# A change to a kernel

A Trainium2 kernel in raw Bass. Each change is traced through the code before it is run; then its result is given, and at the end why.

## The inputs

From the reference program:

~~~python
kernel_name = 'mk_gnn_preln_d4_gnn_r16_dd09b7'
~~~

The reference program's inputs, by name, type and shape:

~~~text
x: float32 [6250, 128]
src: int32 [106250]
dst: int32 [106250]
edge_type_500: int32 [106250]
L0_gnn_rel_emb: float32 [500, 128]
L0_gnn_W_neighbor: float32 [128, 128]
L0_gnn_loop_weight: float32 [128, 128]
L1_gnn_W_in: float32 [128, 256]
L1_gnn_b_in: float32 [256]
L1_gnn_router_W: float32 [3, 512, 8]
L1_gnn_router_b: float32 [3, 8]
L1_gnn_weak_W: float32 [3, 4, 256, 256]
L1_gnn_weak_b: float32 [3, 4, 256]
L1_gnn_strong_W1: float32 [3, 4, 256, 512]
L1_gnn_strong_b1: float32 [3, 4, 512]
L1_gnn_strong_W2: float32 [3, 4, 512, 256]
L1_gnn_strong_b2: float32 [3, 4, 256]
L1_gnn_conf_W: float32 [3, 256, 1]
L1_gnn_conf_b: float32 [3, 1]
L1_gnn_W_out: float32 [256, 128]
L1_gnn_b_out: float32 [128]
L2_gnn_W1: float32 [128, 128]
L2_gnn_b1: float32 [128]
L2_gnn_W2: float32 [128, 1]
L2_gnn_b2: float32 [1]
L2_gnn_W4: float32 [128, 128]
L2_gnn_b4: float32 [128]
L3_gnn_Wl: float32 [3, 128, 128]
L3_gnn_bl: float32 [3, 128]
L3_gnn_Wr: float32 [3, 128, 128]
~~~

## The kernel

This version passes the check below. Parts that the changes do not touch are left out, as marked.

~~~python
import concourse.bass as bass
from concourse import mybir
from contextlib import ExitStack, contextmanager
N = 6250
E = 106250
D = 128
H = 256
RELS = 500
NE = 8
NW = 4
P = 128
GROUP = 4
# ... lines 13 to 29 left out
BIASES = 2 * NW * H
# ... lines 31 to 36 left out
BLOCKS_PER_CHUNK = NODE_BLOCKS // CHUNKS
HALF_COLS = BLOCKS_PER_CHUNK * P // 2
BATCH = 7
# ... lines 40 to 67 left out
        self.eng, self.sem, self.n = eng, sem, 0
# ... lines 69 to 72 left out
class Results:
    def __init__(self, sem, names):
        self.sem, self.names = sem, names.split()
        assert len(set(self.names)) == len(self.names)
    def at(self, name, i):
        return i * len(self.names) + (len(self.names) + self.names.index(name) + 1)
    def before(self, name, i):
        return i * len(self.names) + (self.names.index(name) + 1)
class Maker:
    def __init__(self, eng, mine, i):
        self.eng, self.mine, self.i, self.next = eng, mine, i, 0
    def done(self, name, ins, wait=False):
        assert self.mine.names[self.next] == name, (self.mine.names[self.next], name)
        self.next += 1
        ins.then_inc(self.mine.sem, 1)
        if wait:
            self.need(self.mine, name)
    def need(self, results, name):
        self.eng.wait_ge(results.sem, results.at(name, self.i))
    def need_before(self, results, name):
        self.eng.wait_ge(results.sem, results.before(name, self.i))
    def apart(self):
        self.eng.nop(nofuse=True)
def gnn_kernel(nc, t, out):
    ctx = ExitStack()
    with ctx:
# ... lines 99 to 114 left out
        rows256 = [dram(f"rows256_{k}", [NPAD, H]) for k in range(2)]
        parts128 = [dram(f"parts128_{k}", [NPAD, PARTS * D], B16) for k in range(2)]
        parts256 = [dram(f"parts256_{k}", [NPAD, PARTS * H], B16) for k in range(2)]
# ... lines 118 to 150 left out
        def setup():
            with ExitStack() as tmp:
                ip = tmp.enter_context(psum("setup_ps", [P, 8, 512]))
                stage = acc[:, :, :].rearrange("p a n -> p (a n)")
                at = [0]
                def part(n, rows=P):
                    at[0] += n
                    return stage[0:rows, at[0] - n:at[0]]
# ... lines 159 to 390 left out
        def edge_pass(table, width, work, rel_emb=None, edge_net=None, prologue=None):
            first_round()
            two = width == H or rel_emb is not None
            n_sums = 2 if (two or edge_net) else 1
            rounds = nc.values_load(more[0:1, 0:1], min_val=0, max_val=NPAD // WIN) + 1
            with ExitStack() as tmp:
# ... lines 397 to 401 left out
                bufs = work.buffers(tmp)
                names = ["idx_ready", "onehot_ready", "tiles_done", "added", "finished", "block_in", "late_in", "block_out",
                         "pe_result", "act_result", "dve_result", "pe_late", "act_late", "dve_late",
                         "small_loaded", "large_loaded", "down_loaded"]
                if rel_emb is not None:
                    iota16 = tmp.enter_context(sbuf("iota16", [P, REL_BLOCKS * P], F16))
                    ones16 = tmp.enter_context(sbuf("ones16", [P, P], B16))
                    type_hot = tmp.enter_context(sbuf("type_hot", [P, HALF, REL_BLOCKS * P], B16))
                    counts = tmp.enter_context(sbuf("counts", [P, 2, REL_BLOCKS, WIN]))
                    counts_ps = tmp.enter_context(psum("counts_ps", [P, 2, 512]))
                    names += ["type_hot_ready", "counted", "counts_ready", "consts_ready"]
                if edge_net:
                    (w2, b2) = edge_net
                    onehot_t = tmp.enter_context(sbuf("onehot_t", [WIN, 2, HALF * P], B16))
                    relb = tmp.enter_context(sbuf("relb", [WIN, 2, HALF * P]))
                    ywin = tmp.enter_context(sbuf("ywin", [WIN, GROUPS, PARTS * D], B16))
                    hidden = tmp.enter_context(sbuf("hidden", [P, GROUP, D]))
                    dot = tmp.enter_context(sbuf("dot", [P, 2, GROUP]))
                    weight = tmp.enter_context(sbuf("weight", [P, 2, GROUP]))
                    onehot_w = tmp.enter_context(sbuf("onehot_w", [P, 2, GROUP, WIN]))
                    zt = tmp.enter_context(psum("zt", [P, 2, GROUP, P]))
                    names += ["rel_loaded0", "rel_loaded1", "z_done", "net_own", "dot_done", "weight_done",
                              "weighted"] + [f"ywin_loaded{g}" for g in range(GROUPS)]
                def programs(block, sems, loop):
                    sem = dict(zip(names, sems))
                    tiles_done, added, finished = sem["tiles_done"], sem["added"], sem["finished"]
                    idx_ready, onehot_ready = sem["idx_ready"], sem["onehot_ready"]
                    work.bind(sem, bufs, loop == "edges")
                    def over(eng, per_tile, per_tile_last=None):
                        def step(i, works, per_tile=per_tile):
                            due = [[w, 0] for w in works]
                            for k in range(RING):
                                per_tile(i, k)
                                for one in due:
                                    while one[1] <= k:
                                        one[1] = next(one[0], RING)
                            for w, _ in due:
                                assert next(w, None) is None, "all of a block's work has its place in the step"
                        def when_due(load):
                            return load if work.LATE and eng is not nc.sync else load()
                        def block_at(i):
                            return eng.value_load(step_block[0:1, bass.ds(i, 1)], min_val=0, max_val=SPARE_BLOCK)
                        if loop == "edges":
                            work.credits(eng)
                            step(0, [])
# ... lines 447 to 453 stand in the diff
                                    pass
                            else:
                                def full_step(i, per_tile):
                                    b = None if eng is nc.tensor else when_due(lambda: block_at(i))
                                    step(i, [work.part(eng, i - 1, b, i * GROUPS + BANKS_FREE)], per_tile)
                                with eng.Fori(1, STEPS - (1 if per_tile_last else 0)) as i:
                                    full_step(i, per_tile)
                                if per_tile_last:
                                    full_step(STEPS - 1, per_tile_last)
                            work.leave(eng, STEPS - 1)
                        else:
                            start = eng.value_load(tail_start[0:1, 0:1], min_val=0, max_val=LAST)
                            work.credits(eng)
                            with eng.Fori(0, LAST + 1 - start) as i:
                                b = nc.s_assert_within(start + i, 0, LAST, skip_runtime_bounds_check_because="i ends at LAST")
                                for _ in work.part(eng, i, when_due(lambda: b), None):
                                    pass
                                if work.LATE:
                                    for _ in work.late_part(eng, i, b):
                                        pass
                    BANKS_FREE = 2
                    @block.gpsimd
                    def _(pool):
                        if loop != "edges":
                            return
                        with pool.Fori(0, STEPS) as i:
                            for k in range(RING):
                                h, c = divmod(k, HALF)
                                if c == 0:
                                    pool.wait_ge(idx_ready, i * 2 + (h + 1))
                                pool.wait_ge(tiles_done, i * RING + (k + 1))
                                pool.nop(nofuse=True)
                                nc.gpsimd.indirect_dma_start(
                                    ring[:, k, :], None, table,
                                    bass.IndirectOffsetOnAxis(ap=idx[:, h, c:c + 1].bitcast(U32), axis=0),
                                ).then_inc(gathered[k], 16)
                    @block.scalar
                    def _(act):
                        def load_rel(i, h):
                            act.wait_ge(onehot_ready, (i - 1) * 2 + (h + 1))
                            load_targets(i, h)
                        def load_targets(i, h):
                            act.dma_start(relb[:, h, :].rearrange("p (g j) -> p g j", j=ROW),
# ... lines 497 to 505 left out
                        def tile(i, k):
# ... lines 507 to 512 left out
                            if rel_emb is not None and q == 0:
# ... lines 514 to 542 left out
                    def _(dve):
# ... lines 544 to 552 left out
                        def type_hots(i, g):
                            if rel_emb is not None:
# ... lines 555 to 602 left out
                        if loop == "edges":
                            dve.sem_inc(added, 2)
                            if rel_emb is not None:
# ... lines 606 to 612 left out
                            if rel_emb is not None:
# ... lines 614 to 625 left out
                    def _(pe):
# ... lines 627 to 664 left out
                        def tile(i, k):
# ... lines 666 to 668 left out
                            if q == 0:
                                pe.wait_ge(added, i * GROUPS + (g + 1))
                                if rel_emb is not None:
                                    count_types(i, g)
                            if rel_emb is None:
                                burst = width == H
# ... lines 675 to 699 left out
                        if loop == "edges":
                            pe.sem_inc(tiles_done, RING)
                            if edge_net:
                                for k in range(GROUP):
                                    hidden_net(0, k)
                        if edge_net:
                            over(pe, net_tile, lambda i, k: net_tile(i, k, ahead=False))
                        else:
                            over(pe, tile)
                with nc.Fori(0, rounds):
                    with phase(nc, bank, *names, pool_dmas=gathered) as (block, sems):
                        programs(block, sems, "edges")
                    next_round()
                with phase(nc, bank, *names) as (block, sems):
                    programs(block, sems, "blocks")
        class Work:
            LATE = False
            def bind(self, sem, bufs, in_pass):
                self.sem, self.b, self.in_pass = sem, bufs, in_pass
                self.pe = Results(sem["pe_result"], self.PE)
                self.act = Results(sem["act_result"], self.ACT)
                self.dve = Results(sem["dve_result"], self.DVE)
                self.pe2 = self.act2 = self.dve2 = None
                if self.LATE:
                    self.pe2 = Results(sem["pe_late"], self.PE_LATE)
                    self.act2 = Results(sem["act_late"], self.ACT_LATE)
                    self.dve2 = Results(sem["dve_late"], self.DVE_LATE)
            def results(self, eng):
                for e, both in ((nc.tensor, (self.pe, self.pe2)), (nc.scalar, (self.act, self.act2)),
                                (nc.vector, (self.dve, self.dve2))):
                    if e is eng:
                        return both
                return (None, None)
            def credits(self, eng):
                for r in self.results(eng):
                    if r is not None and r.names:
                        eng.sem_inc(r.sem, len(r.names))
                if eng is nc.sync:
                    eng.sem_inc(self.sem["finished"], 1)
                    eng.sem_inc(self.sem["block_out"], 16)
            def part(self, eng, i, b, added):
                for e, f in ((nc.tensor, self.on_pe), (nc.scalar, self.on_act), (nc.vector, self.on_dve), (nc.sync, self.on_sp)):
                    if e is eng:
# ... lines 743 to 753 stand in the diff
                m.apart()
                for dst, src in pairs:
                    m.eng.dma_start(dst, src).then_inc(self.sem["block_in"], 16)
            def loaded(self, m, n):
                m.eng.wait_ge(self.sem["block_in"], m.i * (16 * n) + 16 * n)
            def sums_ready(self, m, added):
                if added is not None:
                    m.eng.wait_ge(self.sem["added"], added)
                m.apart()
            def stored(self, m, stores):
                m.apart()
                for dst, src in stores:
                    m.eng.dma_start(dst, src).then_inc(self.sem["block_out"], 16)
            def finish(self, m, n):
                m.eng.wait_ge(self.sem["block_out"], m.i * (16 * n) + (16 * n + 16))
                m.apart()
                m.eng.sem_inc(self.sem["finished"], 1)
            CUT = " cut0 left cut1 cut2"
            def cut_dve(self, m, x, left, cut):
                m.done("cut0", nc.vector.tensor_copy(cut[0], x), wait=True)
                m.done("left", nc.vector.tensor_tensor(left, x, cut[0], ALU.subtract), wait=True)
                m.done("cut1", nc.vector.tensor_copy(cut[1], left), wait=True)
                m.done("cut2", nc.vector.tensor_tensor(cut[2], left, cut[1], ALU.subtract))
            NORM_DVE = "stats meanvar var_eps rstd shift"
            NORM_ACT = "norm_root h_row"
            def norm_dve(self, m, x, s, at):
                m.done("stats", nc.vector.bn_stats(s[:, 0:6], x), wait=True)
                m.eng.nop(nofuse=True)
                m.done("meanvar", nc.vector.bn_aggr(s[:, 6:8], s[:, 0:6]), wait=True)
                m.done("var_eps", nc.vector.tensor_scalar(s[:, 8:9], s[:, 7:8], LN_EPS, None, ALU.add))
                yield at
                m.need(self.act, "norm_root")
                m.done("rstd", nc.vector.reciprocal(s[:, 10:11], s[:, 9:10]), wait=True)
                m.done("shift", nc.vector.scalar_tensor_tensor(out=s[:, 11:12], in0=s[:, 6:7], scalar=-1.0,
                                                               in1=s[:, 10:11], op0=ALU.mult, op1=ALU.mult))
            def norm_act(self, m, x, s, h, at):
                m.need(self.dve, "var_eps")
                m.done("norm_root", nc.scalar.activation(s[:, 9:10], s[:, 8:9], ACT.Sqrt))
                yield at
                m.need(self.dve, "shift")
                m.done("h_row", nc.scalar.activation(h, x, ACT.Relu, bias=s[:, 11:12], scale=s[:, 10:11]))
        def rows_of(table, b, lo=0, hi=None):
            return table[bass.ds(b * P, P), lo:(hi or table.shape[1])]
        class Layer0(Work):
# ... lines 798 to 803 left out
            def buffers(self, tmp):
                s = {n: tmp.enter_context(sbuf(n, [P, w])) for n, w in
                     (("h", D), ("x", D), ("agg", P), ("deg", P), ("ht", P), ("rdeg", P), ("u", D), ("col", 4),
                      ("st", 12), ("h2", D), ("h2t", P), ("row", H), ("left", H))}
                s["cut"] = tmp.enter_context(sbuf("cut", [P, PARTS, H], B16))
# ... lines 809 to 823 left out
            def on_act(self, act, m, i, b, added):
# ... lines 825 to 827 left out
                nc.scalar.copy(s["agg"][:, :], acc[:, 0, blk])
# ... lines 829 to 836 left out
                yield from self.norm_act(m, s["x"][:, :], s["st"], s["h2"][:, :], 8)
# ... lines 838 to 840 left out
            def on_dve(self, dve, m, i, b, added):
# ... lines 842 to 864 left out
                yield from self.norm_dve(m, s["x"][:, :], s["st"], 8)
                yield 11
                m.need(self.pe, "h_win")
                m.done("next_row", nc.vector.tensor_tensor(s["row"][:, :], p["pc"][:, 0:H], self.b_in, ALU.add), wait=True)
                self.cut_dve(m, s["row"][:, :], s["left"][:, :], [s["cut"][:, c, :] for c in range(PARTS)])
            def on_pe(self, pe, m, i, b, added):
# ... lines 871 to 873 left out
                m.done("agg_w", nc.tensor.matmul(p["pb"][:, 0:D], s["agg"][:, :], self.wn, start=True, stop=True))
                m.done("deg_col", nc.tensor.matmul(p["pb"][:, P:P + 1], s["deg"][:, :], mean_col[:, :], start=True,
                                                   stop=True))
                yield 3
                self.loaded(m, 2)
                m.done("h_t", nc.tensor.transpose(p["pa"][:, 0:P], s["h"][:, :], ident[:, :]))
                yield 5
                m.need(self.dve, "h_t_sb")
                m.done("h_wl", nc.tensor.matmul(p["pc"][:, 0:D], s["ht"][:, :], self.wl, start=True, stop=True))
                yield 9
                m.need(self.act, "h_row")
                m.done("h2_t", nc.tensor.transpose(p["pa"][:, 0:P], s["h2"][:, :], ident[:, :]))
                yield 10
                m.need(self.act, "h2_t_sb")
                m.done("h_win", nc.tensor.matmul(p["pc"][:, 0:H], s["h2t"][:, :], self.w_in, start=True, stop=True))
        class Layer1(Work):
            LATE = True
            PE = "h_t weak0 logits weak1 up0 up1 down0 up2 down1 up3"
            ACT = "cleared h_t_sb relu_w0 exps relu_w1 relu0 relu1 relu2 relu3"
            DVE = ("agg logits_sb top topi topf diff neg_conf plus1 recips gate0 gate1 pick0 pick1 gates "
                   "mix0 mix1 mix2 mix3 mix4 mix5")
            PE_LATE = "down2 down3"
            ACT_LATE = ""
            DVE_LATE = "mix6 next_row" + Work.CUT
            PE_LAST = " row_t h_out h2_t h2_w"
            ACT_LAST = "row_t_sb norm_root h_row h2_t_sb"
            DVE_LAST = " x_part new_x " + Work.NORM_DVE + " next_y y_b1" + Work.CUT + " next_h"
            def __init__(self, cur, nxt, w, last=None):
                self.cur, self.nxt, self.w, self.last = cur, nxt, w, last
                if last:
                    self.PE_LATE = self.PE_LATE + self.PE_LAST
                    self.ACT_LATE = self.ACT_LAST
                    self.DVE_LATE = self.DVE_LATE.replace(Work.CUT, "") + self.DVE_LAST
            def buffers(self, tmp):
                s = {n: tmp.enter_context(sbuf(n, sh)) for n, sh in
                     (("h", [P, H]), ("ht", [P, 2, P]), ("agg", [P, 2, P]), ("rdeg", [P, P]), ("lg", [P, NE + 1]),
                      ("top", [P, 8]), ("topf", [P, 2]), ("col", [P, 8]), ("ecol", [P, 2]), ("g1", [P, NE]),
                      ("g2", [P, NE]), ("gate", [P, NE]), ("weak", [P, NW, H]), ("strong", [P, 2, 4, P]),
                      ("row", [P, H]), ("left", [P, H]))}
                s["topi"] = tmp.enter_context(sbuf("topi", [P, 8], U32))
                s["cut"] = tmp.enter_context(sbuf("cut", [P, PARTS * (D if self.last else H)], B16))
                if self.last:
                    s |= {n: tmp.enter_context(sbuf(n, sh)) for n, sh in
                          (("ht2", [P, 2, P]), ("x", [P, D]), ("st", [P, 12]), ("hn", [P, D]), ("hnt", [P, P]), ("u", [P, D]),
# ... lines 918 to 924 stand in the diff
                m.need_before(self.dve, "mix0")
                self.loads(m, [(s["h"][:, :], rows_of(rows256[self.cur], b)), (s["rdeg"][:, :], rdeg_dram[:, bass.ds(b * P, P)])])
                yield RING
            def on_act(self, act, m, i, b, added):
                s, p = self.b
                yield 1
                b = b()
                m.need(self.dve, "agg")
                m.apart()
                for a in range(2):
                    ins = nc.scalar.copy(acc[:, a, bass.ds(b * P, P)], zeros[:, :])
                m.done("cleared", ins)
                yield 2
                m.need(self.pe, "h_t")
                m.done("h_t_sb", nc.scalar.copy(s["ht"][:, :, :], p["route"].rearrange("p (a j) -> p a j", j=P)))
                def relu_weak(q):
                    m.need(self.pe, f"weak{q}")
                    m.need_before(self.dve, f"mix{2 * q + 1}")
                    m.done(f"relu_w{q}", nc.scalar.activation(s["weak"][:, 2 * q:2 * q + 2, :],
                                                              p["hid"][:, q, :].rearrange("p (e f) -> p e f", f=H), ACT.Relu))
                yield 3
                relu_weak(0)
                yield 5
                m.need(self.dve, "neg_conf")
                m.done("exps", nc.scalar.activation(s["ecol"][:, :], s["col"][:, 0:2], ACT.Exp))
                relu_weak(1)
                if self.in_pass:
                    act.wait_ge(self.sem["small_loaded"], self.w["small"])
                for e, at in enumerate((6, 8, 11, 14)):
                    yield at
                    m.need(self.pe, f"up{e}")
                    if e >= 2:
                        m.need(self.pe, f"down{e - 2}")
                    else:
                        m.need_before(self.pe2, f"down{e + 2}")
                    bank_at = (2, 0, 1, 2)[e]
                    for j in range(4):
                        ins = nc.scalar.activation(s["strong"][:, e % 2, j, :], p["hid"][:, bank_at, j * P:(j + 1) * P],
                                                   ACT.Relu, bias=self.w["s1_b"][:, e, j:j + 1])
                    m.done(f"relu{e}", ins)
            def mix(self, m, name, out, expert, e, so_far):
                m.done(name, nc.vector.scalar_tensor_tensor(out=out, in0=expert, scalar=self.b[0]["gate"][:, e:e + 1],
                                                            in1=so_far, op0=ALU.mult, op1=ALU.add), wait=True)
            def on_dve(self, dve, m, i, b, added):
                s, p = self.b
                col, row = s["col"], s["row"][:, :]
                b = b()
                self.sums_ready(m, added)
                self.loaded(m, 2)
                m.need_before(self.pe, "up3")
                m.done("agg", nc.vector.tensor_tensor(s["agg"][:, :, :], acc[:, :, bass.ds(b * P, P)],
                                                      s["rdeg"][:, :].unsqueeze(1).to_broadcast([P, 2, P]), ALU.mult))
                yield 4
                if self.in_pass:
                    dve.wait_ge(self.sem["small_loaded"], self.w["small"])
                m.need(self.pe, "logits")
                lg = s["lg"][:, 0:NE]
                m.done("logits_sb", nc.vector.tensor_tensor(s["lg"][:, :], p["route"][:, 0:NE + 1],
                                                            self.w["router_b"][:, :], ALU.add), wait=True)
                dve.nop(nofuse=True)
                m.done("top", nc.vector.max(s["top"][:, :], lg), wait=True)
                dve.nop(nofuse=True)
                m.done("topi", nc.vector.max_index(s["topi"][:, :], s["top"][:, :], lg), wait=True)
# ... lines 988 to 994 stand in the diff
                m.done("gate0", nc.vector.tensor_tensor(col[:, 6:7], col[:, 4:5], col[:, 5:6], ALU.mult), wait=True)
                m.done("gate1", nc.vector.tensor_tensor(col[:, 7:8], col[:, 6:7], s["ecol"][:, 0:1], ALU.mult), wait=True)
                m.done("pick0", nc.vector.tensor_scalar(s["g1"][:, :], iota_row0[:, 0:NE], s["topf"][:, 0:1], col[:, 6:7],
                                                        ALU.is_equal, ALU.mult))
                m.done("pick1", nc.vector.tensor_scalar(s["g2"][:, :], iota_row0[:, 0:NE], s["topf"][:, 1:2], col[:, 7:8],
                                                        ALU.is_equal, ALU.mult), wait=True)
                m.done("gates", nc.vector.tensor_tensor(s["gate"][:, :], s["g1"][:, :], s["g2"][:, :], ALU.add), wait=True)
                yield 7
                m.need(self.act, "relu_w0")
                if self.last:
                    m.need_before(self.pe2, "row_t")
                else:
                    dve.wait_ge(self.sem["block_out"], i * 32 + 16)
                self.mix(m, "mix0", row, s["weak"][:, 0, :], 0, s["h"][:, :])
                self.mix(m, "mix1", row, s["weak"][:, 1, :], 1, row)
                yield 8
                m.need(self.act, "relu_w1")
                self.mix(m, "mix2", row, s["weak"][:, 2, :], 2, row)
                self.mix(m, "mix3", row, s["weak"][:, 3, :], 3, row)
                yield 10
                m.need(self.pe, "down0")
                self.mix(m, "mix4", row, p["y"][:, 0, 0:H], NW, row)
                yield 13
                m.need(self.pe, "down1")
                self.mix(m, "mix5", row, p["y"][:, 1, 0:H], NW + 1, row)
            def down(self, m, e):
                s, p, w = *self.b, self.w
                y = p["y"][:, e % 2, 0:H]
                nc.tensor.matmul(y, w["ones3"][0:PARTS, :], w["bias"][0:PARTS, NW * H + e * H:NW * H + (e + 1) * H], start=True,
                                 stop=False)
                for k in range(4):
                    ins = nc.tensor.matmul(y, s["strong"][:, e % 2, k, :], w["s2"][:, k, e, :], start=False, stop=(k == 3))
                m.done(f"down{e}", ins)
            def on_pe(self, pe, m, i, b, added):
                s, p = self.b
                w = self.w
                yield 2
# ... lines 1032 to 1040 stand in the diff
                def weak(q):
                    m.need_before(self.act, f"relu{q + 1}")
                    hid = p["hid"][:, q, :]
                    nc.tensor.matmul(hid, w["ones3"][0:PARTS, :], w["bias"][0:PARTS, q * 2 * H:(q + 1) * 2 * H], start=True,
                                     stop=False)
                    for k in range(2):
                        ins = nc.tensor.matmul(hid, s["agg"][:, k, :],
                                               w["weak"][:, k, 2 * q:2 * q + 2, :].rearrange("p e f -> p (e f)"), start=False,
                                               stop=(k == 1))
                    m.done(f"weak{q}", ins)
                def up(e):
                    if e in (0, 3):
                        m.need_before(self.act, "relu3") if e == 0 else m.need(self.act, "relu0")
                    else:
                        m.need(self.act, f"relu_w{e - 1}")
                    bank_at = (2, 0, 1, 2)[e]
                    for j in range(4):
                        for k in range(2):
                            ins = nc.tensor.matmul(p["hid"][:, bank_at, j * P:(j + 1) * P], w["s1"][:, k, e, j * P:(j + 1) * P],
                                                   s["agg"][:, k, :], start=(k == 0), stop=(k == 1))
                    m.done(f"up{e}", ins)
                m.need(self.dve, "agg")
                if self.in_pass:
                    pe.wait_ge(self.sem["large_loaded"], w["large"])
                weak(0)
                yield 3
                m.need(self.act, "h_t_sb")
                cols = [s["ht"][:, k, :] for k in range(2)] + [s["agg"][:, k, :] for k in range(2)]
                for k in range(4):
                    ins = nc.tensor.matmul(p["route"][:, 0:NE + 1], cols[k], w["router"][:, k, :], start=(k == 0),
                                           stop=(k == 3))
                m.done("logits", ins)
                weak(1)
                yield 5
                up(0)
                yield 6
                up(1)
                yield 8
                if self.in_pass:
                    pe.wait_ge(self.sem["down_loaded"], w["down"])
                m.need(self.act, "relu0")
                m.need_before(self.dve2, "mix6")
                self.down(m, 0)
                yield 9
                up(2)
                yield 11
                m.need(self.act, "relu1")
                m.need_before(self.dve2, "next_row")
# ... lines 1089 to 1095 stand in the diff
                self.down(m, 2)
                yield 1
                m.need(self.act, "relu3")
                m.need(self.dve, "mix5")
# ... lines 1100 to 1108 stand in the diff
                yield 6
                m.need(self.act2, "row_t_sb")
                for k in range(2):
# ... lines 1112 to 1121 stand in the diff
                s, _ = self.b
                n = 3 if self.last else 2
                if self.last:
                    sp.wait_ge(self.sem["block_out"], i * (16 * n) + 16)
                    sp.nop(nofuse=True)
                    sp.dma_start(s["x"][:, :], rows_of(x_rows, b)).then_inc(self.sem["late_in"], 16)
                    m.need(self.dve2, "new_x")
                    self.stored(m, [(rows_of(x_rows, b), s["x"][:, :])])
                    m.need(self.dve2, "next_h")
                    self.stored(m, [(rows_of(parts_yb, b), s["cut"][:, :]), (rows_of(rows_yh, b), s["yh"][:, :])])
                else:
                    m.need(self.dve2, "next_row")
                    self.stored(m, [(rows_of(rows256[self.nxt], b), s["row"][:, :])])
                    m.need(self.dve2, "cut2")
                    self.stored(m, [(rows_of(parts256[self.nxt], b), s["cut"][:, :])])
                if not self.in_pass:
                    sp.wait_ge(self.sem["block_out"], i * (16 * n) + (16 * n + 16))
                    sp.nop(nofuse=True)
                yield RING
            def leave(self, eng, blocks):
                if eng is nc.sync:
                    eng.wait_ge(self.sem["block_out"], blocks * (48 if self.last else 32) + 16)
                    eng.nop(nofuse=True)
            def late_act(self, act, m, i, b):
# ... lines 1146 to 1162 stand in the diff
                s, p = self.b
                row = s["row"][:, :]
                yield 1
                m.need(self.pe2, "down2")
                self.mix(m, "mix6", row, p["y"][:, 0, 0:H], NW + 2, row)
                yield 2
                m.need(self.pe2, "down3")
                self.mix(m, "next_row", row, p["y"][:, 1, 0:H], NW + 3, row)
# ... lines 1171 to 1177 stand in the diff
                m.done("new_x", nc.vector.tensor_tensor(s["x"][:, :], s["x"][:, :], s["u"][:, :], ALU.add), wait=True)
                x, st = s["x"][:, :], s["st"]
                m.done("stats", nc.vector.bn_stats(st[:, 0:6], x), wait=True)
# ... lines 1181 to 1192 stand in the diff
                m.done("y_b1", nc.vector.tensor_tensor(s["u"][:, :], p["misc"][:, 0:D], self.last["b1"], ALU.add), wait=True)
                self.cut_dve(m, s["u"][:, :], s["left"][:, 0:D], [s["cut"][:, c * D:(c + 1) * D] for c in range(PARTS)])
                m.done("next_h", nc.vector.tensor_copy(s["yh"][:, D:H], s["hn"][:, :]))
        class Layer2(Work):
            PE = "agg_t w_col h_t h_w4"
            ACT = "sums_in cleared norm_root h_row"
            DVE = "w_sb h_t_sb part0 part1 part2 new_x " + Work.NORM_DVE + Work.CUT
            def __init__(self, w4, b4):
                self.w4, self.b4 = w4, b4
            def buffers(self, tmp):
                s = {n: tmp.enter_context(sbuf(n, [P, w])) for n, w in
                     (("h", D), ("x", D), ("agg", P), ("wsum", P), ("ht", P), ("u", D), ("v", D), ("col", 1),
                      ("st", 12), ("h2", D), ("left", D))}
                s["cut"] = tmp.enter_context(sbuf("cut", [P, PARTS, D], B16))
                p = {n: tmp.enter_context(psum(n, [P, 512])) for n in ("pa", "pb", "pc")}
                return s, p
            def on_sp(self, sp, m, i, b, added):
                s, _ = self.b
                self.loads(m, [(s["h"][:, :], rows_of(rows_yh, b, D, YH)), (s["x"][:, :], rows_of(x_rows, b))])
                m.need(self.dve, "new_x")
                self.stored(m, [(rows_of(x_rows, b), s["x"][:, :])])
                m.need(self.act, "h_row")
                self.stored(m, [(rows_of(rows128[0], b), s["h2"][:, :])])
                m.need(self.dve, "cut2")
                self.stored(m, [(rows_of(parts128[0], b), s["cut"][:, :, :].rearrange("p c d -> p (c d)"))])
                self.finish(m, 3)
                yield RING
            def on_act(self, act, m, i, b, added):
                s, _ = self.b
                blk = bass.ds(b * P, P)
                self.sums_ready(m, added)
                nc.scalar.copy(s["agg"][:, :], acc[:, 0, blk])
                m.done("sums_in", nc.scalar.copy(s["wsum"][0:1, :], acc[0:1, 1, blk]), wait=True)
                m.apart()
                nc.scalar.copy(acc[:, 0, blk], zeros[:, :])
                m.done("cleared", nc.scalar.copy(acc[0:1, 1, blk], zeros[0:1, :]))
                yield 8
                yield from self.norm_act(m, s["x"][:, :], s["st"], s["h2"][:, :], 10)
            def on_dve(self, dve, m, i, b, added):
                s, p = self.b
                yield 2
                m.need(self.pe, "w_col")
                m.done("w_sb", nc.vector.tensor_copy(s["col"][:, :], p["pb"][:, P:P + 1]))
# ... lines 1236 to 1249 left out
                yield from self.norm_dve(m, s["x"][:, :], s["st"], 9)
# ... lines 1251 to 1253 left out
            def on_pe(self, pe, m, i, b, added):
# ... lines 1255 to 1257 left out
                m.done("agg_t", nc.tensor.transpose(p["pb"][:, 0:P], s["agg"][:, :], ident[:, :]))
# ... lines 1259 to 1340 left out
        def count_edges(block_base, column_of, source_of, begin):
# ... lines 1342 to 1349 left out
            with ExitStack() as tmp:
# ... lines 1351 to 1363 left out
                with phase(nc, bank, *names) as (block, sems):
# ... lines 1365 to 1368 left out
                    def _(sp):
                        with sp.Fori(0, CHUNKS) as i:
                            for q in range(batches):
                                sp.wait_ge(localised, i * batches + (q + 1))
                                for n in range(BATCH):
                                    at = sp.value_load(begin[0:1, bass.ds(i * per_turn + (q * BATCH + n), 1)], min_val=0,
                                                       max_val=TCOLS * P - LANES * P)
                                    sp.dma_start(held[:, q, n, :, :], codes[bass.ds(at, LANES * P), :]
# ... lines 1377 to 1518 left out
        def dense_pass(l, w3, bufs):
# ... lines 1520 to 1523 left out
            agg, sq, xt, r, u, left = (bufs[n] for n in ("agg", "sq", "xt", "r", "u", "left"))
# ... lines 1525 to 1530 left out
            def cols_of(b):
                at = b % BLOCKS_PER_CHUNK * P
                return slice(at, at + P)
# ... lines 1534 to 1536 left out
            with ExitStack() as tmp:
                ps = tmp.enter_context(psum("agg_ps", [P, 2, 512]))
                xt_ps, xw_ps, aw_ps, sq_ps = (tmp.enter_context(psum(n, [P, 512])) for n in ("xt_ps", "xw_ps", "aw_ps", "sq_ps"))
                with phase(nc, bank, *names) as (block, sems):
# ... lines 1541 to 1562 left out
                    def _(pe):
# ... lines 1564 to 1578 left out
                        def sums_w(g):
# ... lines 1580 to 1582 left out
                            for j, b in enumerate(blocks_of(g)):
                                nc.tensor.matmul(aw_ps[:, j * D:(j + 1) * D], agg[:, cols_of(b)], w3[:, 0, :], start=True,
# ... lines 1585 to 1612 left out
                    def _(act):
                        for g in range(halves + 1):
                            h = g - 1
                            if g:
                                at = h % 2 * HALF_COLS
                                act.wait_ge(sem["agg_in"], h + 1)
                                nc.scalar.activation(sq[:, at:at + HALF_COLS], agg[:, at:at + HALF_COLS],
# ... lines 1620 to 1648 left out
                    def _(dve):
                        own = Chain(dve, sem["own_s"])
                        for g in range(halves + 1):
# ... lines 1652 to 1695 left out
                            if g < halves:
                                at = g % 2 * HALF_COLS
                                node = g * HALF_COLS
                                dve.wait_ge(sem["multiplied"], UNITS * (g + 1))
                                nc.vector.scalar_tensor_tensor(out=agg[:, at:at + HALF_COLS], in0=ps[:, g % 2, 0:HALF_COLS],
                                                               scalar=counts_hold[:, :], in1=acc[:, 0, node:node + HALF_COLS],
                                                               op0=ALU.mult, op1=ALU.add).then_inc(sem["agg_in"], 1)
        def dense_layers(lay, w3):
# ... lines 1704 to 1716 left out
            for n in ("agg", "sq"):
                bufs[n] = lay.enter_context(sbuf(n, [P, 2 * HALF_COLS]))[:, :]
            bufs["xt"] = lay.enter_context(sbuf("xt", [P, 4 * P]))[:, :]
            for k, n in enumerate(("r", "u", "left")):
                at = 2 * words + k * 4 * D
                bufs[n] = flat[:, at:at + 4 * D].rearrange("p (b d) -> p b d", d=D)
# ... lines 1723 to 1844 left out
        with ExitStack() as lay:
            def weight(name, shape):
                return lay.enter_context(sbuf(name, shape))
            wn, wl, w_in, b_in = (weight("wn", [P, D]), weight("wl", [P, D]), weight("w_in", [P, H]), weight("b_in", [P, H]))
# ... lines 1849 to 1867 left out
        with ExitStack() as lay:
# ... lines 1869 to 1876 left out
            for l in range(3):
                edge_pass(parts256[l % 2], H, Layer1(l % 2, (l + 1) % 2, w, last if l == 2 else None),
                          prologue=load_experts(l, w))
        with ExitStack() as lay:
# ... lines 1881 to 1884 left out
            edge_pass(rows_yh, H, Layer2(w4[:, :], b4[:, :]), edge_net=(w2[:, :], b2[:, :]))
# ... lines 1886 to 1895 left out
def kernel(**inputs):
    import numpy as _np
    import concourse.bacc as _bacc
    from concourse import mybir as _mybir
    from concourse.bass_utils import run_bass_kernel_spmd as _run
# ... lines 1901 to 1909 left out
    return r.results[0]["out_x"][:N]
~~~

## The check

Each version is built for the chip and then run in the instruction-level simulator with its race detector on. The run must end, and the outputs must be finite and agree with the reference within bounds. A version can fail by a data race, a semaphore race, a deadlock, NaN or inf, wrong values, a read of memory that it has not written, or a refusal by the build. The simulator fills memory that was never written with NaN and refuses most reads of bytes that still belong to an earlier tile. The race detector takes semaphore waits and drains, with what follows from them, as order. Queue order serves between TensorE's matmuls and transposes, except in the row-tile case below; on another engine it does not order a compute instruction's write after an earlier compute instruction's read, whatever the distance. It also counts as data races, when nothing orders them, two engines on one PSUM bank and 32-partition quadrant, reads included; two matmuls from different row tiles of one tiling mode into one bank and quadrant; and two Pool instructions in which different Q7 cores both read or both write the same 16 partitions, the cores being counted from each operand's start partition. A wait on an engine's compute instruction covers its earlier compute instructions. Most reads of SBUF or PSUM bytes last written under another tensor's name are refused, padding included.

## Change 1, to the kernel above

~~~diff
--- before.py
+++ after.py
@@ -447,7 +447,7 @@
                             if work.LATE:
                                 step(1, [work.part(eng, 0, when_due(lambda: block_at(1)), GROUPS + BANKS_FREE)])
                                 with eng.Fori(2, STEPS) as i:
-                                    works = [work.late_part(eng, i - 2, block_at(i - 1) if eng is nc.sync else None),
+                                    works = [work.late_part(eng, i - 2, block_at(i - 1) if eng is nc.sync else None, routed=True),
                                              work.part(eng, i - 1, when_due(lambda: block_at(i)), i * GROUPS + BANKS_FREE)]
                                     step(i, works[::-1] if eng is nc.sync else works)
                                 for _ in work.late_part(eng, STEPS - 2, block_at(STEPS - 1) if eng is nc.sync else None):
@@ -743,11 +743,12 @@
                         if not self.LATE:
                             eng.wait_ge(self.sem["finished"], i + 1)
                         yield from f(eng, Maker(eng, self.results(eng)[0], i), i, b, added)
-            def late_part(self, eng, i, b):
+            def late_part(self, eng, i, b, routed=False):
                 for e, f in ((nc.tensor, self.late_pe), (nc.scalar, self.late_act), (nc.vector, self.late_dve),
                              (nc.sync, self.late_sp)):
                     if e is eng:
-                        yield from f(eng, Maker(eng, self.results(eng)[1], i), i, b)
+                        yield from (f(eng, Maker(eng, self.results(eng)[1], i), i, b, routed) if e is nc.tensor
+                                    else f(eng, Maker(eng, self.results(eng)[1], i), i, b))
             def leave(self, eng, blocks):
                 pass
             def loads(self, m, pairs):
@@ -918,7 +919,7 @@
                            ("yh", [P, YH]))}
                 p = {"hid": tmp.enter_context(psum("hid", [P, 3, 512])), "y": tmp.enter_context(psum("y", [P, 2, 512])),
                      "misc": tmp.enter_context(psum("misc", [P, 512]))}
-                p["route"] = p["y"][:, 0, H:2 * H] if self.last else p["misc"][:, 0:H]
+                p["route"] = p["misc"][:, 0:H]
                 return s, p
             def on_sp(self, sp, m, i, b, added):
                 s, _ = self.b
@@ -988,7 +989,7 @@
                 m.done("topf", nc.vector.tensor_copy(s["topf"][:, :], s["topi"][:, 0:2]))
                 m.done("diff", nc.vector.tensor_tensor(col[:, 0:1], s["top"][:, 1:2], s["top"][:, 0:1], ALU.subtract))
                 m.done("neg_conf", nc.vector.tensor_scalar(col[:, 1:2], s["lg"][:, NE:NE + 1], -1.0, None, ALU.mult))
-                yield 6
+                yield 5
                 m.need(self.act, "exps")
                 m.done("plus1", nc.vector.tensor_scalar(col[:, 2:4], s["ecol"][:, :], 1.0, None, ALU.add), wait=True)
                 m.done("recips", nc.vector.reciprocal(col[:, 4:6], col[:, 2:4]), wait=True)
@@ -1032,9 +1033,9 @@
                 if self.in_pass:
                     pe.wait_ge(self.sem["small_loaded"], w["small"])
                 self.loaded(m, 2)
+                m.need_before(self.dve, "logits_sb")
                 if self.last:
-                    m.need_before(self.dve2, "mix6")
-                m.need_before(self.dve, "logits_sb")
+                    m.need_before(self.dve2, "y_b1")
                 for a in range(2):
                     ins = nc.tensor.transpose(p["route"][:, a * P:(a + 1) * P], s["h"][:, a * P:(a + 1) * P], ident[:, :])
                 m.done("h_t", ins)
@@ -1089,7 +1090,7 @@
                 self.down(m, 1)
                 yield 13
                 up(3)
-            def late_pe(self, pe, m, i, b):
+            def late_pe(self, pe, m, i, b, routed):
                 s, p = self.b
                 m.need(self.act, "relu2")
                 m.need(self.dve, "mix4")
@@ -1100,9 +1101,10 @@
                 self.down(m, 3)
                 if not self.last:
                     return
-                yield 4
+                yield 5
+                if routed:
+                    pe.wait_ge(self.dve.sem, self.dve.at("logits_sb", i + 1))
                 m.need(self.dve2, "next_row")
-                m.need_before(self.dve2, "y_b1")
                 for a in range(2):
                     ins = nc.tensor.transpose(p["misc"][:, a * P:(a + 1) * P], s["row"][:, a * P:(a + 1) * P], ident[:, :])
                 m.done("row_t", ins)
@@ -1112,10 +1114,10 @@
                     ins = nc.tensor.matmul(p["misc"][:, 0:D], s["ht2"][:, k, :], self.last["w_out"][:, k, :],
                                            start=(k == 0), stop=(k == 1))
                 m.done("h_out", ins)
-                yield 12
+                yield 9
                 m.need(self.act2, "h_row")
                 m.done("h2_t", nc.tensor.transpose(p["misc"][:, 0:P], s["hn"][:, :], ident[:, :]))
-                yield 14
+                yield 11
                 m.need(self.act2, "h2_t_sb")
                 m.done("h2_w", nc.tensor.matmul(p["misc"][:, 0:D], s["hnt"][:, :], self.last["w1"], start=True, stop=True))
             def late_sp(self, sp, m, i, b):
@@ -1146,17 +1148,17 @@
                 s, p = self.b
                 if not self.last:
                     return
-                yield 5
+                yield 6
                 m.need(self.pe2, "row_t")
                 m.done("row_t_sb", nc.scalar.copy(s["ht2"][:, :, :], p["misc"][:, 0:H].rearrange("p (a j) -> p a j", j=P)))
-                yield 9
+                yield 7
                 m.need(self.dve2, "var_eps")
                 m.done("norm_root", nc.scalar.activation(s["st"][:, 9:10], s["st"][:, 8:9], ACT.Sqrt))
-                yield 11
+                yield 9
                 m.need(self.dve2, "shift")
                 m.done("h_row", nc.scalar.activation(s["hn"][:, :], s["x"][:, :], ACT.Relu, bias=s["st"][:, 11:12],
                                                      scale=s["st"][:, 10:11]))
-                yield 13
+                yield 10
                 m.need(self.pe2, "h2_t")
                 m.done("h2_t_sb", nc.scalar.copy(s["hnt"][:, :], p["misc"][:, 0:P]))
             def late_dve(self, dve, m, i, b):
@@ -1171,7 +1173,7 @@
                 if not self.last:
                     self.cut_dve(m, row, s["left"][:, :], [s["cut"][:, c * H:(c + 1) * H] for c in range(PARTS)])
                     return
-                yield 8
+                yield 6
                 m.need(self.pe2, "h_out")
                 m.done("x_part", nc.vector.tensor_tensor(s["u"][:, :], p["misc"][:, 0:D], self.last["b_out"], ALU.add), wait=True)
                 dve.wait_ge(self.sem["late_in"], i * 16 + 16)
@@ -1181,12 +1183,12 @@
                 dve.nop(nofuse=True)
                 m.done("meanvar", nc.vector.bn_aggr(st[:, 6:8], st[:, 0:6]), wait=True)
                 m.done("var_eps", nc.vector.tensor_scalar(st[:, 8:9], st[:, 7:8], LN_EPS, None, ALU.add))
-                yield 10
+                yield 8
                 m.need(self.act2, "norm_root")
                 m.done("rstd", nc.vector.reciprocal(st[:, 10:11], st[:, 9:10]), wait=True)
                 m.done("shift", nc.vector.scalar_tensor_tensor(out=st[:, 11:12], in0=st[:, 6:7], scalar=-1.0,
                                                                in1=st[:, 10:11], op0=ALU.mult, op1=ALU.mult))
-                yield 15
+                yield 12
                 m.need(self.pe2, "h2_w")
                 dve.wait_ge(self.sem["block_out"], i * 48 + 16)
                 m.done("next_y", nc.vector.tensor_copy(s["yh"][:, 0:D], p["misc"][:, 0:D]))
~~~

### Trace

1. Hunks in order.
 - Step driver: `late_part(..., routed=True)` inside `eng.Fori(2, STEPS)`; the trailing call keeps the default.
 - `late_part`: passes `routed` to `late_pe` only.
 - `Layer1.buffers`: `p["route"]` of the last layer moves from the upper half of `y` bank 0 to `misc`.
 - `on_dve`: the wait on `exps` moves from tile 6 to 5.
 - `on_pe`: before the `h_t` transposes, the last layer now waits `need_before(self.dve2, "y_b1")` instead of `"mix6"`.
 - `late_pe`: signature; `row_t` moves from 4 to 5, gains a wait on `logits_sb` of block `i + 1`, loses `need_before(self.dve2, "y_b1")`; `h2_t` 12 to 9, `h2_w` 14 to 11.
 - `late_act`: yields 5, 9, 11, 13 become 6, 7, 9, 10.
 - `late_dve`: yields 8, 10, 15 become 6, 8, 12.

2. Signature and argument flow. `late_part` is a generator, and the conditional expression picks `f(eng, Maker(...), i, i_b, routed)` for `nc.tensor` and the four-argument call for the others. Only `late_pe` gained a parameter. The "blocks" loop calls `work.late_part(eng, i, b)`, so `routed` is False there. This closes at those call lines.

3. Shape of the new `route`. `misc` is `[P, 512]` in fp32, one 2 KiB bank, and `p["misc"][:, 0:H]` is 256 columns. The two transposes fill 0:128 and 128:256, and the logits take `0:NE + 1`, which is 9 columns. Layers 0 and 1 of this work already use this slice. No allocation grows. The operand is legal.

4. Counter arithmetic. `at(name, i) = i*len + len + idx + 1` and `before(name, i) = i*len + idx + 1`. `credits` adds `len(r.names)` once. The counter therefore starts at `len`, and after block j completes `name` it is `len + j*len + idx + 1`, which equals `at(name, j)` and also `before(name, j + 1)`. So `need_before(name)` issued by a Maker with index j means "block j−1 has done `name`". With j = 0 the need is `idx + 1 <= len`, met by the credit.

5. Which blocks share a step? In step i the works are `late_part(eng, i - 2, ...)` and `part(eng, i - 1, ...)`. Step 1 runs only part of block 0. Step 2 runs part of block 1 beside the late part of block 0. A middle step, say 20, runs part 19 and late 18. In step `STEPS - 1`, part `STEPS - 2` runs beside late `STEPS - 3`, and late `STEPS - 2` follows the loop. Thus part j is always beside late j−1.

6. Order on the PE queue within a step. `step` starts each work with `due = [w, 0]` and, after each tile k, advances a work `while one[1] <= k`. For PE in step 2:
 - k = 0: late 0 runs to its `yield 1`, including `self.down(m, 2)`; part 1 stops at `yield 2`.
 - k = 1: late 0 runs from `m.need(self.act, "relu3")` through `self.down(m, 3)` to `yield 5`.
 - k = 2: part 1 reaches its `h_t` preamble.
 - k = 3: part 1 issues `logits`.
 - k = 5: late 0 waits for `logits_sb` of block 1 and issues `row_t`.
 - k = 6: `h_out`; k = 9: `h2_t`; k = 11: `h2_w`.

7. The new wait in `row_t`: `pe.wait_ge(self.dve.sem, self.dve.at("logits_sb", i + 1))` with late index 0 asks for block 1's `logits_sb`. DVE produces it at its k = 4 from PE's `logits` at k = 3. On its own this wait is ordered sensibly: part 1's route use of `misc` ends before late 0's `row_t` overwrites it. In the last, unrouted call there is no block `i + 1`, so leaving the wait out is consistent there.

8. The new wait before `h_t`: does `need_before(self.dve2, "y_b1")` name a block that has already passed through the PE queue? Part 1's Maker has index 1, so the value is `before("y_b1", 1) = len + idx + 1`. By step 4 that is reached only when late block 0 performs `y_b1`. By step 5 late block 0 runs in this same step 2. The old wait on `"mix6"` had the same index, but `mix6` of late 0 needs only `down2`, issued by PE at k = 0, and DVE executes it at its k = 1; that one could be met at k = 2. `y_b1` must be followed separately.

9. Producer chain of late 0's `y_b1`. In `late_dve`, `yield 12` precedes `m.need(self.pe2, "h2_w")`, then `next_y`, then `y_b1`. `h2_w` is issued by PE at k = 11 of step 2, after `m.need(self.act2, "h2_t_sb")`. That depends on `h2_t` (PE, k = 9), on `h_row`, `shift`, `var_eps`, `x_part`, on `h_out` (PE, k = 6) and on `row_t` (PE, k = 5). All of these PE instructions stand behind the wait at k = 2 in PE's own instruction stream.

10. Can PE get past the wait another way? A semaphore wait holds the sequencer's later instructions; the Trainium skill's tensor engine page says the reorder window pulls only LDWEIGHTS ahead, while MATMULs stay in program order. Only DVE's late work increments `dve_late`, through `m.done`, and its credit has been spent on index 0. The value is `len + 2` at most when late 0 has done `mix6` and `next_row`, since `x_part` needs `h_out`. `y_b1` stands far later in `DVE_LATE`. Nothing else printed adds to that semaphore.

11. A second closed loop confirms it: late j−1's `row_t` waits for part j's `logits_sb`; that follows part j's `logits`, which follows part j's `h_t`; that waits for late j−1's `y_b1`, which follows late j−1's `row_t`. So moving tile positions alone would not open it; even with unlimited skew among engines each member waits on the next.

12. Is it reached? `l == 2` constructs `Layer1(..., last)`, and `self.last` guards the new line. The step 2 loop body is the first iteration of `Fori(2, STEPS)`, so it occurs in the first round of the third layer pass. The number of rounds does not matter. In step 1 part 0 uses the credit and proceeds, so the stop is in step 2. In the "blocks" phase part j follows all of late j−1, so the same wait would be met there, but that phase is never reached.

13. Remaining places.
 - DVE at k = 5 waits `exps`, which ACT issues at its own k = 5 after `neg_conf`; DVE did `neg_conf` at k = 4, so no cycle there.
 - ACT late at 6 waits for `row_t` of PE k = 5, and DVE late at 6 waits for `h_out`, each forward in order apart from the blocked PE.
 - PSUM races on `misc` before the stop: part 0's `h_t`, `h_t_sb`, `logits`, `logits_sb` are chained by `need` lines, and late 0 has not touched `misc` by k = 2 of step 2.
 No earlier data race is found in the changed accesses.

14. Weighing: the cycle in steps 8 to 11 is certain on every schedule and comes before any hazard in the reused bank could occur. The forecast is a hang: PE stands at the `y_b1` wait in step 2 of the last Layer1 pass, with DVE and ACT waiting behind it.

Verdict before the run: it deadlocks (chance of passing: 2 in 100).

### Result

The version deadlocked.

~~~text
DeadlockException: Deadlock detected!
simulate(): machine quiescent with 10 timeline(s) still parked — deadlock:
  The program has branches, so an instruction said to be still to come may never run.
  Core 0: PE is stuck at I-11435 (Matmult, kernel.py:1040): signal13 (Sem113) is 18 and must be >= 27. ACT I-17617 (DMACopy, kernel.py:1645) would add 16, but comes 381 instructions after I-10184, where ACT is stuck; 70 more instructions would add to it.
  Core 0: ACT is stuck at I-10184 (TensorCopy, kernel.py:940): signal8 (Sem108) is 20 and must be >= 21. DVE I-17839 (TensorScalarPtr, kernel.py:1663) would add 1, but comes 657 instructions after I-10777, where DVE is stuck; 87 more instructions would add to it.
  Core 0: DVE is stuck at I-10777 (EventSemaphore, just before kernel.py:599): signal2 (Sem102) is 48 and must be >= 52. ACT I-17602 (Activation, kernel.py:1621) would add 1, but comes 373 instructions after I-10184, where ACT is stuck; 70 more instructions would add to it.
  Core 0: PL is stuck at I-26165 (FusedRegOps, just before kernel.py:486): signal0 (Sem100) is 6 and must be >= 7. ACT I-10035 (TensorCopy, kernel.py:504) adds 1 on each pass of its loop, and ACT is stuck in that loop at I-10184; 324 more instructions would add to it.
  Core 0: SP is stuck a
~~~

## Trying a fix

Steps 8 to 11 found it: PE's 27 is 16 + 11, `before("y_b1", 1)`; 18 is 16 + 2, after late block 0's `next_row`. In the pass, late block j−2 must precede `h_t`; `late_pe`'s earlier `mix5` wait orders it. Only "blocks" needs the new wait.

~~~diff
--- before.py
+++ after.py
@@ -1035,5 +1035,5 @@
                 self.loaded(m, 2)
                 m.need_before(self.dve, "logits_sb")
-                if self.last:
+                if self.last and not self.in_pass:
                     m.need_before(self.dve2, "y_b1")
                 for a in range(2):
~~~

PE can issue part j's `h_t`, so `logits_sb` releases late j−1's `row_t`. DVE does late j−2's `y_b1` at tile 12 and part j−1's `mix5` at 13; PE waits for that `mix5` before `h_t`, so `misc` is free. The "blocks" phase keeps its direct wait. The main risk is a cycle hidden among the moved tile positions and left-out tile code; the printed waits all lead forward. No storage or semaphore count changes. Chance of passing: 86 in 100.

The patched version passed the check.

The run confirms that the deadlock is gone and the simulator finds no new fault; the patched version was not run on a chip. The patch cures the fault and keeps the moved tiles. "Only "blocks" needs the new wait" is false: there `late_sp` waits on `block_out` before the next loads, and `loaded` already orders `h_t` after `y_b1`. In the pass two routes order it: `y_b1` at tile 12 precedes the `mix5` at 13 that PE waits for, and SP waits for late block j−2's `next_h`, which follows `y_b1`, before it issues block j's loads, which PE awaits in `loaded`. The wait kept for "blocks" is therefore redundant.

## Why change 1 failed

The code decides this case: `need_before` names the block before its Maker's index. The wait on `y_b1` moved from `late_pe` into `on_pe`, whose index is one higher in the same step. Before the change, `late_pe` thus asked for block j−2, finished in the preceding step, and the last layer's `route` lay in `y` bank 0, apart from `misc`.

A chip would hang too: the waits are circular in the code, and the Trainium skill's hang page lists unsatisfiable semaphore waits as a cause.

The trace in hindsight. Step 8 decided it, with the producer chain of steps 9 and 10. Step 2 misquotes the call as "`i, i_b, routed`"; the code has `i, b, routed`. Step 11's second loop, through `logits_sb`, is sound in the code, though the message reports the blocked PE wait and not that loop. The patched version, with the tile positions unchanged, settles that they were not the cause. Step 12's remark that the wait would be satisfied in the "blocks" phase follows from the loop's order, part j after all of late j−1, and the patched version, which keeps the wait there, passed. The deciding steps needed no left-out line.

To carry over. When a `need_before` wait moves between `late_part` and `part`, recompute which block its Maker index names, and check that this block's result does not depend on later instructions of the waiting engine.
